# A change to a kernel

A Trainium2 kernel in raw Bass. Each change is traced through the code before it is run; then its result is given, and at the end why.

## The inputs

From the reference program:

~~~python
kernel_name = 'mk_adaln_d1_jaxref_r8_e9b776'
~~~

The reference program's inputs, by name, type and shape:

~~~text
L0_attn_x: float32 [4, 1024, 128]
L0_attn_W_up: float32 [128, 128]
L0_attn_W_v: float32 [128, 128]
L0_attn_W_proj: float32 [128, 128]
L0_attn_identity: float32 [128]
L0_attn_W_scan_raw: float32 [128, 128]
L0_ffn_gate_w: float32 [128, 8]
L0_ffn_w1: float32 [8, 128, 512]
L0_ffn_w2: float32 [8, 512, 128]
L0_c: float32 [4, 128]
L0_wmod: float32 [128, 768]
~~~

## The kernel

This version passes the check below. Parts that the changes do not touch are left out, as marked.

~~~python
from contextlib import ExitStack
import concourse.bass as bass
from concourse import mybir
F32 = mybir.dt.float32
I32 = mybir.dt.int32
ALU = mybir.AluOpType
ACT = mybir.ActivationFunctionType
AX = mybir.AxisListType.X
P = 128
LANES = 4
GROW, GROW_STEPS = (3.4445, -4.7750, 2.0315), 11
POLISH, POLISH_STEPS = (1.875, -1.25, 0.375), 3
POLAR_STEPS = GROW_STEPS + POLISH_STEPS
def adaln_block(nc, x, W_up, W_v, W_proj, identity, W_scan_raw, gate_w, w1, w2, c, wmod, out):
    B, T, C = x.shape
    E, _, F = w1.shape
    J = T // P
    HD = C // LANES
    KEYS = LANES - 1
    FC = F // P
    SCALE = float(HD) ** -0.5
    LEVELS = T.bit_length() - 1
    SPLIT = 2
    STEPS_BESIDE, STEPS_AFTER = 3, 2
    SCATTERS = 4
    assert C == P and J == 8
    SLOTS = 2 * J
    PAIRS = B // 2
    BLOCKS = 2 * SLOTS + E - 1
    MOST = 2 * P * J // P
    CHUNK = 8
    CHUNKS = -(-BLOCKS // CHUNK)
    ZERO_ROWS = 13
    assert BLOCKS % ZERO_ROWS == 0
    order = [(b, n) for pair in range(0, B, 2) for n in range(LEVELS) for b in (pair, pair + 1)]
    SA, CA, GA, SB, CB, GB = range(6)
    with ExitStack() as ctx:
        def sb(name, shape, dt=F32):
            return ctx.enter_context(nc.sbuf_tensor(name, shape, dt))
        def ps(name, shape):
            return ctx.enter_context(nc.psum_tensor(name, shape, F32))
        def sem(name):
            return ctx.enter_context(nc.semaphore(name))
        eye = sb("eye", [P, P])
# ... lines 45 to 55 left out
        ct_silu = sb("ct_silu", [P, B])
        mod = sb("mod", [P, B, 6, C])
        ident_row = sb("ident_row", [P // 2, C])
        ident = sb("ident", [P // 2, J, C])
        lane_sq = sb("lane_sq", [P, J, LANES])
        early_first = sb("early_first", [P, E])
        gram = sb("gram", [P, P])
# ... lines 63 to 70 left out
        q_sb = sb("q_sb", [P, B, J, C])
        v_sb = sb("v_sb", [P, B, J, C])
# ... lines 73 to 77 left out
        terms = sb("terms", [P, J, LANES, KEYS, HD])
# ... lines 79 to 94 left out
        newton = sb("newton", [P, 2, J, LANES])
        root = sb("root", [P, 2, J, LANES])
        sign, size = z[:, 0, 0:B], z[:, 0, B:2 * B]
        zeros = terms[:].rearrange("p j l m d -> p (j l m d)")[:, 0:ZERO_ROWS * C]
        h_t = sb("h_t", [P, J * P])
        stat = sb("stat", [P, B, 8, J])
        logit = sb("logit", [P, 2, SLOTS, E])
        top = sb("top", [P, 2, SLOTS])
        is_top = sb("is_top", [P, 2, SLOTS, E])
        first = sb("first", [P, 2, SLOTS])
        choice = sb("choice", [P, 2, E, SLOTS])
        chosen = sb("chosen", [P, E, SLOTS])
        second = sb("second", [P, 3, SLOTS])
        weight = sb("weight", [P, PAIRS, 2, SLOTS])
        w_out = sb("w_out", [P, B, C])
        upper = sb("upper", [P, P])
        none = sb("none", [P, P])
# ... lines 112 to 119 left out
        over = sb("over", [P, E, MOST])
# ... lines 121 to 127 left out
        row = sb("row", [P, PAIRS, 2, SLOTS], I32)
        passed = sb("passed", [1, BLOCKS, E - 1])
        expert_f = sb("expert_f", [1, BLOCKS])
        expert_of = sb("expert_of", [1, PAIRS, BLOCKS], I32)
        rows_sb = sb("rows_sb", [P, 2, CHUNK, C])
        rows_t = sb("rows_t", [P, 2, P])
        hid = sb("hid", [P, 2, F])
        hid_t = sb("hid_t", [P, 2, FC, P])
        sorted_h = [nc.dram_tensor(f"sorted_h{i}", (BLOCKS * P, C), F32).ap() for i in range(PAIRS)]
        sorted_y = [nc.dram_tensor(f"sorted_y{i}", (BLOCKS * P, C), F32).ap() for i in range(PAIRS)]
        ps_t = ps("ps_t", [P, J * P])
        ps_v = ps("ps_v", [P, J * P])
        ps_h = ps("ps_h", [P, 2, 512])
        ps_y = ps("ps_y", [P, 2, 512])
        weights_in, polar_in, mod_in, x_in, ident_in, experts_in = (
            sem(n) for n in ("weights_in", "polar_in", "mod_in", "x_in", "ident_in", "experts_in"))
        consts = sem("consts")
        dve_const = sem("dve_const")
        ident_ready = sem("ident_ready")
        wt_done, wt_copied = sem("wt_done"), sem("wt_copied")
        silu_exp, silu_ready = sem("silu_exp"), sem("silu_ready")
        mod_done, mod_copied, mod_ready = sem("mod_done"), sem("mod_copied"), sem("mod_ready")
# ... lines 150 to 155 left out
        rows_t_full, rows_t_ready, hid_full, hid_ready = (
            sem("rows_t_full"), sem("rows_t_ready"), sem("hid_full"), sem("hid_ready"))
        hid_t_full, hid_t_ready, y_full, y_ready = (
            sem("hid_t_full"), sem("hid_t_ready"), sem("y_full"), sem("y_ready"))
        zeros_ready, zeroed = sem("zeros_ready"), sem("zeroed")
        rows_in, rows_out = [sem("rows_in0"), sem("rows_in1")], [sem("rows_out0"), sem("rows_out1")]
        scattered = [sem(f"scattered{i}") for i in range(PAIRS)]
        gathered = [sem(f"gathered{b}") for b in range(B)]
        centred_ready, sq_ready, var_ready, var_ln, var_exp, h_ready = (
            sem("centred_ready"), sem("sq_ready"), sem("var_ready"), sem("var_ln"), sem("var_exp"), sem("h_ready"))
        left_in = [sem("left_in0"), sem("left_in1")]
# ... lines 167 to 172 left out
            sem("arg_ready"), sem("guess_ready"), sem("scaled_ready"), sem("half_ready"), sem("state_ready"))
        w_out_ready, qv_ready, scaled2_ready, h2_ready = (
            sem("w_out_ready"), sem("qv_ready"), sem("scaled2_ready"), sem("h2_ready"))
        lead_ready, second_exp, chosen_ready, place_ready = (
            sem("lead_ready"), sem("second_exp"), sem("chosen_ready"), sem("place_ready"))
        final_ready, stored = sem("final_ready"), sem("stored")
        dve_done, act_done, pool_done = sem("dve_done"), sem("act_done"), sem("pool_done")
        T_EARLY, V_EARLY = 3, 2
# ... lines 181 to 185 left out
        def put(position, *item):
            beside.setdefault(position, []).append(item)
        for pair in range(PAIRS):
# ... lines 189 to 221 left out
            else:
                put(at + 5, "scatter", pair, 0, 2 * SLOTS)
                load_at = at + 6
            put(load_at, "load", pair * CHUNKS)
            put(load_at, "load", pair * CHUNKS + 1)
            if pair == 0:
                position = load_at
        last_stage = len(order) - 1
        here = 0
        for i in range(BLOCKS + 3):
            put(position, "step", 0, i)
            here += 1
            if here == (STEPS_BESIDE if position <= last_stage else STEPS_AFTER) and position < load_at - 1:
                position, here = position + 1, 0
        last = load_at
        for i in range(BLOCKS + 3):
            put(last, "step", 1, i)
        for pair in range(PAIRS):
            for b in (2 * pair, 2 * pair + 1):
                put(last + 1 + b, "gather", b)
                put(last + 1 + b, "final", b)
        positions = max(beside) + 1
        h_users = [(("h", b), ("q", b)) for b in range(B)]
        for n in range(positions):
# ... lines 246 to 256 left out
        def run_beside(n, does):
            for kind, *of in beside.get(n, ()):
                if kind in does:
                    does[kind](*of)
        def centre_step(b):
            return 3 * b if b else 0
        def variance_step(b):
            return 3 * b + 1 if b else 1
# ... lines 265 to 268 left out
        LEFT_DMAS = 3
        def left_count(b, level):
            return 16 * LEFT_DMAS * sum(bb % 2 == b % 2 for bb, _ in order[:order.index((b, level)) + 1])
        block = ctx.enter_context(nc.Block())
        @block.sync
        def _(sp):
            sp.dma_start(scan_raw[:], W_scan_raw).then_inc(polar_in, 16)
            sp.dma_start(wmod_sb, wmod).then_inc(mod_in, 16)
            for b in range(B):
                sp.dma_start(x_sb[:, b], x[b].rearrange("(p j) c -> p j c", j=J)).then_inc(x_in, 16)
            sp.dma_start(w1_sb[:], w1.rearrange("e c f -> c e f")).then_inc(experts_in, 16)
            sp.dma_start(w2_sb[:], w2.rearrange("e (k p) c -> p e k c", p=P)).then_inc(experts_in, 16)
            sp.wait_ge(zeros_ready, 1)
            for pair in range(PAIRS):
                for a in range(BLOCKS // ZERO_ROWS):
                    sp.dma_start(sorted_h[pair].rearrange("(p a) c -> p (a c)", p=P)
                                 [:, a * ZERO_ROWS * C:(a + 1) * ZERO_ROWS * C], zeros).then_inc(zeroed, 16)
            sp.wait_ge(ident_ready, 1)
            for n, (b, level) in enumerate(order):
                d = 1 << level
                dst, src, mid = left[:, b % 2], q_sb[:, b], J // 2
                if level == 0:
                    sp.wait_ge(v_free, v_use["q", b] + 1)
                    if b >= 2:
                        sp.wait_ge(state_ready, order.index((b - 2, LEVELS - 1)) + 1)
                if d < J:
                    if level > 0:
                        sp.wait_ge(state_ready, order.index((b, level - 1)) + 1)
                    sp.dma_start(dst[:, d:J], src[:, 0:J - d]).then_inc(left_in[b % 2], 16)
                    sp.dma_start(dst[1:P, 0:d], src[0:P - 1, J - d:J]).then_inc(left_in[b % 2], 16)
                    sp.dma_start(dst[0:1, 0:d], ident[0:1, 0:d]).then_inc(left_in[b % 2], 16)
                else:
                    a = d // J
                    sp.wait_ge(half_ready, order.index((b, level - 1)) + 1)
                    sp.dma_start(dst[a:P, 0:mid], src[0:P - a, 0:mid]).then_inc(left_in[b % 2], 16)
                    sp.wait_ge(state_ready, order.index((b, level - 1)) + 1)
                    sp.dma_start(dst[a:P, mid:J], src[0:P - a, mid:J]).then_inc(left_in[b % 2], 16)
                    sp.dma_start(dst[0:a], ident[0:a]).then_inc(left_in[b % 2], 16)
            for b in range(B):
                sp.wait_ge(final_ready, b + 1)
                sp.dma_start(out[b].rearrange("(p j) c -> p j c", j=J), x_sb[:, b]).then_inc(stored, 16)
            sp.wait_ge(stored, 16 * B)
        @block.gpsimd
        def _(pool):
            nc.gpsimd.memset(eye[:], 0.0).then_inc(pool_done, 1)
            pool.wait_ge(pool_done, 1)
            nc.gpsimd.affine_select(out=eye[:], in_=eye[:], compare_op=ALU.not_equal, fill=1.0, base=0,
                                    pattern=[[-1, P]], channel_multiplier=1).then_inc(consts, 1)
            nc.gpsimd.memset(zeros, 0.0).then_inc(zeros_ready, 1)
            nc.gpsimd.memset(upper[:], 0.0).then_inc(pool_done, 1)
            pool.wait_ge(pool_done, 2)
            nc.gpsimd.affine_select(out=upper[:], in_=upper[:], compare_op=ALU.is_ge, fill=1.0, base=0,
                                    pattern=[[-1, P]], channel_multiplier=1).then_inc(consts, 1)
            nc.gpsimd.iota(many_i[:], [[P, MOST]], base=0, channel_multiplier=0).then_inc(consts, 1)
            nc.gpsimd.iota(block_no_i[:], [[1, BLOCKS]], base=0, channel_multiplier=0).then_inc(consts, 1)
            pool.wait_ge(ident_in, 16)
            nc.gpsimd.tensor_copy(ident[:], ident_row[:].rearrange("p (j c) -> p j c", j=1)
                                  .to_broadcast([P // 2, J, C])).then_inc(ident_ready, 1)
            tt = nc.gpsimd.tensor_tensor
            def differences(n):
                b, level = order[n]
                if level == 0:
                    pool.wait_ge(v_free, v_use["q", b] + 1)
                else:
                    pool.wait_ge(state_ready, order.index((b, level - 1)) + 1)
                if n >= 1:
                    pool.wait_ge(own_prod, n)
                    pool.wait_ge(pool_prod, 2 * n)
                q4 = q_sb[:, b].rearrange("p j (l d) -> p j l d", l=LANES)
                tt(keys[:], q4[:, :, 1:LANES, :], q4[:, :, 0:1, :].to_broadcast([P, J, KEYS, HD]),
                   ALU.subtract).then_inc(keys_ready, 1)
            def products(n):
                b, level = order[n]
                s = b % 2
                pool.wait_ge(left_in[s], left_count(b, level))
                for half in range(2):
                    at = slice(half * J // 2, (half + 1) * J // 2)
                    tt(both[:, s, at], q_sb[:, b, at], left[:, s, at], ALU.add).then_inc(both_ready, 1)
                pool.wait_ge(keys_ready, n + 1)
                if n >= 1:
                    pool.wait_ge(summed, 2 * n)
                l4 = left[:, s].rearrange("p j (l d) -> p j l d", l=LANES)
                tt(prod[:, J // 2:, SPLIT - 1], l4[:, J // 2:, SPLIT - 1:SPLIT, :].to_broadcast([P, J // 2, KEYS, HD]),
                   keys[:, J // 2:], ALU.mult).then_inc(pool_prod, 1)
                for l in range(SPLIT, LANES):
                    last = tt(prod[:, :, l], l4[:, :, l:l + 1, :].to_broadcast([P, J, KEYS, HD]), keys[:], ALU.mult)
                last.then_inc(pool_prod, 1)
            def add_terms(n):
                s = order[n][0] % 2
                pool.wait_ge(terms_ready, n + 1)
                tt(z[:, s].rearrange("p j (l d) -> p j l d", l=LANES), terms[:, :, :, 0], terms[:, :, :, 1],
                   ALU.add).then_inc(pool_sum, 1)
            def finish(n):
                b, level = order[n]
                s = b % 2
                pool.wait_ge(scaled_ready, n + 1)
                for half, ready in ((0, half_ready), (1, state_ready)):
                    at = slice(half * J // 2, (half + 1) * J // 2)
                    tt(q_sb[:, b, at], left[:, s, at], z[:, s, at], ALU.add).then_inc(ready, 1)
            def qv(b):
                pool.wait_ge(state_ready, order.index((b, LEVELS - 1)) + 1)
                tt(q_sb[:, b], q_sb[:, b], v_sb[:, b], ALU.mult).then_inc(qv_ready, 1)
            def shift(b):
                pool.wait_ge(scaled2_ready, b + 1)
                tt(q_sb[:, b], v_sb[:, b], mod[:, b, SB:SB + 1, :].to_broadcast([P, J, C]), ALU.add).then_inc(h2_ready, 1)
            def scatter(pair, start, end):
                if start == 0:
                    pool.wait_ge(place_ready, pair + 1)
                    pool.wait_ge(zeroed, 16 * PAIRS * (BLOCKS // ZERO_ROWS))
                for n in range(start, end):
                    k, i = divmod(n, SLOTS)
                    nc.gpsimd.indirect_dma_start(
                        out=sorted_h[pair], out_offset=bass.IndirectOffsetOnAxis(ap=row[:, pair, k, i:i + 1], axis=0),
                        in_=q_sb[:, 2 * pair + i // J, i % J, :], in_offset=None,
                        bounds_check=BLOCKS * P - 1).then_inc(scattered[pair], 16)
            def gather(b):
                pair = b // 2
                for a in range(2):
                    pool.wait_ge(rows_out[a], 16 * ((CHUNKS * (pair + 1) + 1 - a) // 2))
                for k, dst in ((0, v_sb), (1, q_sb)):
                    for j in range(J):
                        i = (b % 2) * J + j
                        nc.gpsimd.indirect_dma_start(
                            out=dst[:, b, j, :], out_offset=None, in_=sorted_y[pair],
                            in_offset=bass.IndirectOffsetOnAxis(ap=row[:, pair, k, i:i + 1], axis=0),
                            bounds_check=BLOCKS * P - 1).then_inc(gathered[b], 16)
            differences(0)
            products(0)
            differences(1)
            for n in range(positions):
                if n < len(order):
                    add_terms(n)
                    if n + 1 < len(order):
                        products(n + 1)
                    run_beside(n, {"scatter_early": scatter})
                    finish(n)
                    if n + 2 < len(order):
                        differences(n + 2)
                run_beside(n, {"scatter": scatter, "gather": gather, "shift": shift, "qv": qv})
        @block.scalar
        def _(act):
            act.dma_start(ct[:], c.rearrange("b c -> c b"), allow_slow_non_contiguous=True).then_inc(mod_in, 16)
# ... lines 411 to 488 left out
            def square_out(n):
                s = order[n][0] % 2
                act.wait_ge(z_ready, n + 1)
                nc.scalar.activation(z_sq[:, s], z[:, s], ACT.Square, scale=float(HD) ** -0.5).then_inc(zsq_ready, 1)
# ... lines 493 to 510 left out
            def count(pair):
                act.wait_ge(v_full, v_use["count", pair] + 1)
                nc.scalar.activation(counts[:].rearrange("p a n -> p (a n)"), ps_v[:, 0:2 * E * SLOTS],
                                     ACT.Copy).then_inc(v_free, 1)
            def chunk(dram, q):
                first = (q % CHUNKS) * CHUNK
                n = min(CHUNK, BLOCKS - first)
                return (dram[q // CHUNKS][first * P:(first + n) * P].rearrange("(k p) c -> p k c", p=P),
                        rows_sb[:, q % 2, 0:n])
            def load(q):
                if q >= 2:
                    act.wait_ge(rows_out[q % 2], 16 * (q // 2))
                if q % CHUNKS < 2:
                    act.wait_ge(scattered[q // CHUNKS], 16 * 2 * SLOTS)
                src, dst = chunk(sorted_h, q)
                act.dma_start(dst, src).then_inc(rows_in[q % 2], 16)
            def store(q):
                dst, src = chunk(sorted_y, q)
                act.dma_start(dst, src).then_inc(rows_out[q % 2], 16)
            def expert_step(pair, i):
                g = pair * BLOCKS + i
                if i < BLOCKS:
                    act.wait_ge(rows_t_full, g + 1)
                    if g >= 2:
                        act.wait_ge(hid_full, g - 1)
                    nc.scalar.activation(rows_t[:, g % 2], ps_y[:, 0, 0:P], ACT.Copy).then_inc(rows_t_ready, 1)
                if 0 <= i - 1 < BLOCKS:
                    act.wait_ge(hid_full, g)
                    if g >= 3:
                        act.wait_ge(hid_t_full, g - 2)
                    nc.scalar.activation(hid[:, (g - 1) % 2], ps_h[:, 0], ACT.Gelu).then_inc(hid_ready, 1)
                if 0 <= i - 2 < BLOCKS:
                    act.wait_ge(hid_t_full, g - 1)
                    if g >= 4:
                        act.wait_ge(y_full, g - 3)
                    nc.scalar.activation(hid_t[:, g % 2].rearrange("p f t -> p (f t)"), ps_h[:, 1],
                                         ACT.Copy).then_inc(hid_t_ready, 1)
                if 0 <= i - 3 < BLOCKS:
                    act.wait_ge(y_full, g - 2)
                    c, k = divmod(i - 3, CHUNK)
                    q = pair * CHUNKS + c
                    nc.scalar.activation(rows_sb[:, q % 2, k], ps_y[:, 1, 0:C], ACT.Copy).then_inc(y_ready, 1)
                    if k == CHUNK - 1 or i - 3 == BLOCKS - 1:
                        act.wait_ge(y_ready, g - 2)
                        store(q)
                c, k = divmod(i, CHUNK)
                if k == 5 and 2 <= c + 1 < CHUNKS:
                    load(pair * CHUNKS + c + 1)
            for n in range(positions):
                if n == len(order):
                    square_out(n - 1)
# ... lines 562 to 581 left out
        def _(pe):
            def transposes(src, key, ready=None):
                pe.wait_ge(t_free, t_use[key])
                for half in range(2):
                    if ready is not None:
                        pe.wait_ge(*ready[half])
                    for j in range(half * J // 2, (half + 1) * J // 2):
                        last = nc.tensor.transpose(ps_t[:, j * P:(j + 1) * P], src[:, j], eye[:])
                    last.then_inc(t_full, 1)
            def products(src_t, rhs, key, width, t_key):
                pe.wait_ge(v_free, v_use[key])
                for j in range(J):
                    if j % (J // 2) == 0:
                        pe.wait_ge(t_free, t_use[t_key] + j // (J // 2) + 1)
                    last = nc.tensor.matmul(ps_v[:, j * width:(j + 1) * width], src_t[:, j * P:(j + 1) * P], rhs,
                                            start=True, stop=True)
                last.then_inc(v_full, 1)
# ... lines 599 to 664 left out
                products(h_t, w_out[:, b], ("proj", b), C, ("qv", b))
            def gate_products(b):
                pe.wait_ge(h2_ready, b + 1)
                transposes(q_sb[:, b], ("h2", b))
                products(h_t, gate[:], ("gate", b), E, ("h2", b))
            def count(pair):
                pe.wait_ge(chosen_ready, pair + 1)
                pe.wait_ge(v_free, v_use["count", pair])
                each = chosen[:].rearrange("p e i -> p (e i)")
                nc.tensor.matmul(ps_v[:, 0:E * SLOTS], upper[:], each, start=True, stop=True)
                nc.tensor.matmul(ps_v[:, E * SLOTS:2 * E * SLOTS], ones[:], each, start=True,
                                 stop=True).then_inc(v_full, 1)
            def expert(pair, i):
                return nc.tensor.value_load(expert_of[0:1, pair, i:i + 1], min_val=0, max_val=E - 1)
            def expert_step(pair, i):
                g = pair * BLOCKS + i
                if i < BLOCKS:
                    c, k = divmod(i, CHUNK)
                    q = pair * CHUNKS + c
                    if k == 0:
                        pe.wait_ge(rows_in[q % 2], 16 * (q // 2 + 1))
                    if i == 0:
                        pe.wait_ge(place_ready, pair + 1)
                        pe.wait_ge(experts_in, 32)
                    if g >= 1:
                        pe.wait_ge(rows_t_ready, g)
                    nc.tensor.transpose(ps_y[:, 0, 0:P], rows_sb[:, q % 2, k], eye[:]).then_inc(rows_t_full, 1)
                if 0 <= i - 1 < BLOCKS:
                    e = expert(pair, i - 1)
                    pe.wait_ge(rows_t_ready, g)
                    if g >= 2:
                        pe.wait_ge(hid_ready, g - 1)
                    nc.tensor.matmul(ps_h[:, 0], rows_t[:, (g - 1) % 2], w1_sb[:, bass.ds(e, 1), :]
                                     .rearrange("p a f -> p (a f)"), start=True, stop=True).then_inc(hid_full, 1)
                if 0 <= i - 2 < BLOCKS:
                    pe.wait_ge(hid_ready, g - 1)
                    if g >= 3:
                        pe.wait_ge(hid_t_ready, g - 2)
                    for f in range(FC):
                        last = nc.tensor.transpose(ps_h[:, 1, f * P:(f + 1) * P], hid[:, g % 2, f * P:(f + 1) * P],
                                                   eye[:])
                    last.then_inc(hid_t_full, 1)
                if 0 <= i - 3 < BLOCKS:
                    e = expert(pair, i - 3)
                    pe.wait_ge(hid_t_ready, g - 2)
                    if g >= 4:
                        pe.wait_ge(y_ready, g - 3)
                    for f in range(FC):
                        last = nc.tensor.matmul(ps_y[:, 1, 0:C], hid_t[:, (g - 3) % 2, f],
                                                w2_sb[:, bass.ds(e, 1), f, :].rearrange("p a c -> p (a c)"),
                                                start=(f == 0), stop=(f == FC - 1))
                    last.then_inc(y_full, 1)
# ... lines 717 to 723 left out
        def _(dve):
            count = [0]
            def step(ins):
                ins.then_inc(dve_done, 1)
                count[0] += 1
                return count[0]
            def after(n):
                dve.wait_ge(dve_done, n)
# ... lines 732 to 756 left out
            def rows(b, m):
                return mod[:, b, m:m + 1, :].to_broadcast([P, J, C])
            def per_token(a):
                return a.rearrange("p (j c) -> p j c", c=1).to_broadcast([P, J, C])
# ... lines 761 to 793 left out
            def gate_rows():
                for m in (GA, GB):
                    n = step(ts(sign, mod[:, :, m], 0.0, 2.0, ALU.is_ge, ALU.mult))
                    n = step(stt(out=size, in0=mod[:, :, m], scalar=-1.0, in1=mod[:, :, m], op0=ALU.mult, op1=ALU.max))
                    after(n)
                    n = step(ts(size, size, 0.25, None, ALU.max))
                    after(n)
                    n = step(stt(out=mod[:, :, m], in0=sign, scalar=-1.0, in1=size, op0=ALU.add, op1=ALU.mult))
                    after(n)
# ... lines 803 to 832 left out
            gate_rows()
            dve.wait_ge(t_free, 3)
            tt(w_out[:], mod[:, :, GA], w_t[:, 2:3].to_broadcast([P, B, C]), ALU.mult).then_inc(w_out_ready, 1)
            dve.wait_ge(zeroed, 16 * PAIRS * (BLOCKS // ZERO_ROWS))
            def scores(n):
                b, level = order[n]
                s = b % 2
                dve.wait_ge(keys_ready, n + 1)
                dve.wait_ge(left_in[s], left_count(b, level))
                l4 = left[:, s].rearrange("p j (l d) -> p j l d", l=LANES)
                for l in range(SPLIT):
                    h = J // 2 if l == SPLIT - 1 else J
                    last = tt(prod[:, 0:h, l], l4[:, 0:h, l:l + 1, :].to_broadcast([P, h, KEYS, HD]), keys[:, 0:h],
                              ALU.mult)
                last.then_inc(own_prod, 1)
# ... lines 848 to 937 left out
            def weigh(pair):
                dve.wait_ge(second_exp, pair + 1)
                k = step(ts(second[:, 2], second[:, 1], 1.0, None, ALU.add))
                after(k)
                k = step(nc.vector.reciprocal(weight[:, pair, 0], second[:, 2]))
                after(k)
                after(step(tt(weight[:, pair, 1], second[:, 1], weight[:, pair, 0], ALU.mult)))
            def place_rows(pair):
                dve.wait_ge(v_free, v_use["count", pair] + 1)
                k = step(nc.vector.tensor_tensor_scan(run_total[:], counts[:, 1], none[:, 0:E * SLOTS], 0.0, ALU.add,
                                                      ALU.add))
                after(k)
                by_slot = run_total[:].rearrange("p (e i) -> p e i", e=E)
                k = step(nc.vector.tensor_copy(expert_end[:, 1:], by_slot[:, :, SLOTS - 1]))
                flat = place[:].rearrange("p e i -> p (e i)")
                m = step(tt(flat, run_total[:], counts[:, 1], ALU.subtract))
                after(k)
                k = step(tt(expert_count[:], expert_end[:, 1:], expert_end[:, 0:E], ALU.subtract))
                after(m)
                step(tt(flat, flat, counts[:, 0], ALU.add))
                after(k)
                k = step(tt(over[:], expert_count[:].rearrange("p (e n) -> p e n", n=1).to_broadcast([P, E, MOST]),
                            many[:].rearrange("p (e n) -> p e n", e=1).to_broadcast([P, E, MOST]), ALU.is_gt))
                after(k)
                k = step(nc.vector.tensor_reduce(blocks_of[:], over[:], AX, ALU.add))
                after(k)
                k = step(nc.vector.tensor_tensor_scan(blocks_end[:], blocks_of[:], none[:, 0:E], 0.0, ALU.add, ALU.add))
                after(k)
                k = step(tt(blocks_start[:], blocks_end[:], blocks_of[:], ALU.subtract))
                m = step(tt(passed[:], block_no[:].rearrange("p (n e) -> p n e", e=1).to_broadcast([1, BLOCKS, E - 1]),
                            blocks_end[0:1, 0:E - 1].rearrange("p (n e) -> p n e", n=1)
                            .to_broadcast([1, BLOCKS, E - 1]), ALU.is_ge))
                after(k)
                k = step(stt(out=pad[:], in0=blocks_start[:], scalar=float(P), in1=expert_end[:, 0:E], op0=ALU.mult,
                             op1=ALU.subtract))
                after(m)
                m = step(nc.vector.tensor_reduce(expert_f[:], passed[:], AX, ALU.add))
                after(k)
                k = step(tt(place[:], place[:], pad[:].rearrange("p (e i) -> p e i", i=1)
                            .to_broadcast([P, E, SLOTS]), ALU.add))
                after(m)
                step(nc.vector.tensor_copy(expert_of[:, pair], expert_f[:]))
                after(k)
                k = step(tt(masked[:], choice[:], place[:].rearrange("p (a e) i -> p a e i", a=1)
                            .to_broadcast([P, 2, E, SLOTS]), ALU.mult))
                after(k)
                k = step(nc.vector.tensor_reduce(row_f[:], masked[:].rearrange("p a e i -> p a i e"), AX, ALU.add))
                after(k)
                nc.vector.tensor_copy(row[:, pair], row_f[:]).then_inc(place_ready, 1)
            def final(b):
                dve.wait_ge(gathered[b], 16 * 2 * J)
                step(tt(v_sb[:, b], v_sb[:, b], per_token(weight[:, b // 2, 0, b % 2 * J:(b % 2 + 1) * J]), ALU.mult))
                k = step(tt(q_sb[:, b], q_sb[:, b], per_token(weight[:, b // 2, 1, b % 2 * J:(b % 2 + 1) * J]), ALU.mult))
                after(k)
                k = step(tt(v_sb[:, b], v_sb[:, b], q_sb[:, b], ALU.add))
                after(k)
                k = step(tt(v_sb[:, b], v_sb[:, b], rows(b, GB), ALU.mult))
                after(k)
                tt(x_sb[:, b], v_sb[:, b], x_sb[:, b], ALU.add).then_inc(final_ready, 1)
# ... lines 997 to 1015 left out
_INS = ['L0_attn_x', 'L0_attn_W_up', 'L0_attn_W_v', 'L0_attn_W_proj', 'L0_attn_identity', 'L0_attn_W_scan_raw',
        'L0_ffn_gate_w', 'L0_ffn_w1', 'L0_ffn_w2', 'L0_c', 'L0_wmod']
_OUTS = [((4, 1024, 128), 'float32')]
def kernel(**inputs):
# ... lines 1020 to 1025 left out
    for name in _INS:
        a = _np.ascontiguousarray(inputs[name])
        arrays[f"in_{name}_dram"] = a
        args.append(nc.dram_tensor(f"in_{name}_dram", a.shape, _mybir.dt.from_np(a.dtype), kind="ExternalInput").ap())
    for i, (shape, dtype) in enumerate(_OUTS):
        dt = _mybir.dt.from_np(_np.dtype(dtype))
        args.append(nc.dram_tensor(f"out_{i}_dram", shape, dt, kind="ExternalOutput").ap())
# ... lines 1033 to 1037 left out
~~~

## The check

Each version is built for the chip and then run in the instruction-level simulator with its race detector on. The run must end, and the outputs must be finite and agree with the reference within bounds. A version can fail by a data race, a semaphore race, a deadlock, NaN or inf, wrong values, a read of memory that it has not written, or a refusal by the build. The simulator fills memory that was never written with NaN and refuses most reads of bytes that still belong to an earlier tile. The race detector takes semaphore waits and drains, with what follows from them, as order. Queue order serves between TensorE's matmuls and transposes, except in the row-tile case below; on another engine it does not order a compute instruction's write after an earlier compute instruction's read, whatever the distance. It also counts as data races, when nothing orders them, two engines on one PSUM bank and 32-partition quadrant, reads included; two matmuls from different row tiles of one tiling mode into one bank and quadrant; and two Pool instructions in which different Q7 cores both read or both write the same 16 partitions, the cores being counted from each operand's start partition. A wait on an engine's compute instruction covers its earlier compute instructions. Most reads of SBUF or PSUM bytes last written under another tensor's name are refused, padding included.

## Change 1, to the kernel above

~~~diff
--- before.py
+++ after.py
@@ -28,10 +28,12 @@
     PAIRS = B // 2
     BLOCKS = 2 * SLOTS + E - 1
     MOST = 2 * P * J // P
-    CHUNK = 8
+    CHUNK, BUFFERS = 4, 4
     CHUNKS = -(-BLOCKS // CHUNK)
-    ZERO_ROWS = 13
-    assert BLOCKS % ZERO_ROWS == 0
+    WIDE = C + 2
+    BACK_ROWS = 2 * SLOTS * P
+    EMPTY_BLOCKS = -(-BLOCKS // 2)
+    assert EMPTY_BLOCKS > BUFFERS * CHUNK
     order = [(b, n) for pair in range(0, B, 2) for n in range(LEVELS) for b in (pair, pair + 1)]
     SA, CA, GA, SB, CB, GB = range(6)
     with ExitStack() as ctx:
@@ -56,7 +58,7 @@
         ct_silu = sb("ct_silu", [P, B])
         mod = sb("mod", [P, B, 6, C])
         ident_row = sb("ident_row", [P // 2, C])
-        ident = sb("ident", [P // 2, J, C])
+        ident = ident_row[:].rearrange("p (j c) -> p j c", j=1).to_broadcast([P // 2, J, C])
         lane_sq = sb("lane_sq", [P, J, LANES])
         early_first = sb("early_first", [P, E])
         gram = sb("gram", [P, P])
@@ -95,7 +97,8 @@
         newton = sb("newton", [P, 2, J, LANES])
         root = sb("root", [P, 2, J, LANES])
         sign, size = z[:, 0, 0:B], z[:, 0, B:2 * B]
-        zeros = terms[:].rearrange("p j l m d -> p (j l m d)")[:, 0:ZERO_ROWS * C]
+        empty = terms[:].rearrange("p j l m d -> p (j l m d)")[:, 0:EMPTY_BLOCKS * WIDE].rearrange(
+            "p (a c) -> p a c", c=WIDE)
         h_t = sb("h_t", [P, J * P])
         stat = sb("stat", [P, B, 8, J])
         logit = sb("logit", [P, 2, SLOTS, E])
@@ -105,7 +108,6 @@
         choice = sb("choice", [P, 2, E, SLOTS])
         chosen = sb("chosen", [P, E, SLOTS])
         second = sb("second", [P, 3, SLOTS])
-        weight = sb("weight", [P, PAIRS, 2, SLOTS])
         w_out = sb("w_out", [P, B, C])
         upper = sb("upper", [P, P])
         none = sb("none", [P, P])
@@ -129,12 +131,17 @@
         passed = sb("passed", [1, BLOCKS, E - 1])
         expert_f = sb("expert_f", [1, BLOCKS])
         expert_of = sb("expert_of", [1, PAIRS, BLOCKS], I32)
-        rows_sb = sb("rows_sb", [P, 2, CHUNK, C])
+        rows_sb = sb("rows_sb", [P, BUFFERS, CHUNK, WIDE])
+        back_row = sb("back_row", [P, BUFFERS, CHUNK], I32)
         rows_t = sb("rows_t", [P, 2, P])
         hid = sb("hid", [P, 2, F])
         hid_t = sb("hid_t", [P, 2, FC, P])
-        sorted_h = [nc.dram_tensor(f"sorted_h{i}", (BLOCKS * P, C), F32).ap() for i in range(PAIRS)]
-        sorted_y = [nc.dram_tensor(f"sorted_y{i}", (BLOCKS * P, C), F32).ap() for i in range(PAIRS)]
+        sorted_h = [nc.dram_tensor(f"sorted_h{i}", (BLOCKS * P, WIDE), F32).ap() for i in range(PAIRS)]
+        back_y = [nc.dram_tensor(f"back_y{i}", (BACK_ROWS + EMPTY_BLOCKS * P, C), F32).ap() for i in range(PAIRS)]
+        h2 = sb("h2", [P, SLOTS, WIDE])
+        tags = sb("tags", [P, 2, SLOTS, 2])
+        tag_i = sb("tag_i", [P, 2, SLOTS], I32)
+        spare_i = sb("spare_i", [P, EMPTY_BLOCKS], I32)
         ps_t = ps("ps_t", [P, J * P])
         ps_v = ps("ps_v", [P, J * P])
         ps_h = ps("ps_h", [P, 2, 512])
@@ -143,7 +150,6 @@
             sem(n) for n in ("weights_in", "polar_in", "mod_in", "x_in", "ident_in", "experts_in"))
         consts = sem("consts")
         dve_const = sem("dve_const")
-        ident_ready = sem("ident_ready")
         wt_done, wt_copied = sem("wt_done"), sem("wt_copied")
         silu_exp, silu_ready = sem("silu_exp"), sem("silu_ready")
         mod_done, mod_copied, mod_ready = sem("mod_done"), sem("mod_copied"), sem("mod_ready")
@@ -157,10 +163,11 @@
             sem("rows_t_full"), sem("rows_t_ready"), sem("hid_full"), sem("hid_ready"))
         hid_t_full, hid_t_ready, y_full, y_ready = (
             sem("hid_t_full"), sem("hid_t_ready"), sem("y_full"), sem("y_ready"))
-        zeros_ready, zeroed = sem("zeros_ready"), sem("zeroed")
-        rows_in, rows_out = [sem("rows_in0"), sem("rows_in1")], [sem("rows_out0"), sem("rows_out1")]
-        scattered = [sem(f"scattered{i}") for i in range(PAIRS)]
-        gathered = [sem(f"gathered{b}") for b in range(B)]
+        empty_ready, emptied, tagged = sem("empty_ready"), sem("emptied"), sem("tagged")
+        rows_in = [sem(f"rows_in{i}") for i in range(BUFFERS)]
+        rows_back = [sem(f"rows_back{i}") for i in range(BUFFERS)]
+        scattered = [sem(f"scattered{b}") for b in range(B)]
+        back_in = [sem(f"back_in{b}") for b in range(B)]
         centred_ready, sq_ready, var_ready, var_ln, var_exp, h_ready = (
             sem("centred_ready"), sem("sq_ready"), sem("var_ready"), sem("var_ln"), sem("var_exp"), sem("h_ready"))
         left_in = [sem("left_in0"), sem("left_in1")]
@@ -173,8 +180,9 @@
             sem("arg_ready"), sem("guess_ready"), sem("scaled_ready"), sem("half_ready"), sem("state_ready"))
         w_out_ready, qv_ready, scaled2_ready, h2_ready = (
             sem("w_out_ready"), sem("qv_ready"), sem("scaled2_ready"), sem("h2_ready"))
-        lead_ready, second_exp, chosen_ready, place_ready = (
-            sem("lead_ready"), sem("second_exp"), sem("chosen_ready"), sem("place_ready"))
+        lead_ready, second_exp, chosen_ready, place_ready, weight_ready, back_row_ready = (
+            sem("lead_ready"), sem("second_exp"), sem("chosen_ready"), sem("place_ready"), sem("weight_ready"),
+            sem("back_row_ready"))
         final_ready, stored = sem("final_ready"), sem("stored")
         dve_done, act_done, pool_done = sem("dve_done"), sem("act_done"), sem("pool_done")
         T_EARLY, V_EARLY = 3, 2
@@ -222,24 +230,26 @@
             else:
                 put(at + 5, "scatter", pair, 0, 2 * SLOTS)
                 load_at = at + 6
-            put(load_at, "load", pair * CHUNKS)
-            put(load_at, "load", pair * CHUNKS + 1)
+            for q in range(pair * CHUNKS, pair * CHUNKS + BUFFERS):
+                put(load_at, "load", q)
             if pair == 0:
                 position = load_at
         last_stage = len(order) - 1
+        def put_step(position, pair, i, here):
+            put(position, "step", pair, i)
+            if i >= 3:
+                put(position, "back_early" if here < 2 and position <= last_stage else "back", pair, i - 3)
         here = 0
         for i in range(BLOCKS + 3):
-            put(position, "step", 0, i)
+            put_step(position, 0, i, here)
             here += 1
-            if here == (STEPS_BESIDE if position <= last_stage else STEPS_AFTER) and position < load_at - 1:
+            while here >= (STEPS_BESIDE if position <= last_stage else STEPS_AFTER) and position < load_at - 1:
                 position, here = position + 1, 0
         last = load_at
         for i in range(BLOCKS + 3):
-            put(last, "step", 1, i)
-        for pair in range(PAIRS):
-            for b in (2 * pair, 2 * pair + 1):
-                put(last + 1 + b, "gather", b)
-                put(last + 1 + b, "final", b)
+            put_step(last, 1, i, i)
+        for b in range(B):
+            put(last + (0 if b < 2 else 1), "final", b)
         positions = max(beside) + 1
         h_users = [(("h", b), ("q", b)) for b in range(B)]
         for n in range(positions):
@@ -269,6 +279,13 @@
         LEFT_DMAS = 3
         def left_count(b, level):
             return 16 * LEFT_DMAS * sum(bb % 2 == b % 2 for bb, _ in order[:order.index((b, level)) + 1])
+        def chunk_blocks(q):
+            return min(CHUNK, BLOCKS - q % CHUNKS * CHUNK)
+        def back_count(q):
+            return 16 * sum(chunk_blocks(r) for r in range(q % BUFFERS, q + 1, BUFFERS))
+        def in_chunk(pair, i):
+            q = pair * CHUNKS + i // CHUNK
+            return q, q % BUFFERS, i % CHUNK
         block = ctx.enter_context(nc.Block())
         @block.sync
         def _(sp):
@@ -278,12 +295,13 @@
                 sp.dma_start(x_sb[:, b], x[b].rearrange("(p j) c -> p j c", j=J)).then_inc(x_in, 16)
             sp.dma_start(w1_sb[:], w1.rearrange("e c f -> c e f")).then_inc(experts_in, 16)
             sp.dma_start(w2_sb[:], w2.rearrange("e (k p) c -> p e k c", p=P)).then_inc(experts_in, 16)
-            sp.wait_ge(zeros_ready, 1)
+            sp.wait_ge(empty_ready, 1)
             for pair in range(PAIRS):
-                for a in range(BLOCKS // ZERO_ROWS):
-                    sp.dma_start(sorted_h[pair].rearrange("(p a) c -> p (a c)", p=P)
-                                 [:, a * ZERO_ROWS * C:(a + 1) * ZERO_ROWS * C], zeros).then_inc(zeroed, 16)
-            sp.wait_ge(ident_ready, 1)
+                for a in range(0, BLOCKS, EMPTY_BLOCKS):
+                    n = min(EMPTY_BLOCKS, BLOCKS - a)
+                    sp.dma_start(sorted_h[pair].rearrange("(a p) c -> p a c", p=P)[:, a:a + n],
+                                 empty[:, 0:n]).then_inc(emptied, 16)
+            sp.wait_ge(ident_in, 16)
             for n, (b, level) in enumerate(order):
                 d = 1 << level
                 dst, src, mid = left[:, b % 2], q_sb[:, b], J // 2
@@ -305,6 +323,14 @@
                     sp.dma_start(dst[a:P, mid:J], src[0:P - a, mid:J]).then_inc(left_in[b % 2], 16)
                     sp.dma_start(dst[0:a], ident[0:a]).then_inc(left_in[b % 2], 16)
             for b in range(B):
+                if b % 2 == 0:
+                    for q in range((b // 2 + 1) * CHUNKS - BUFFERS, (b // 2 + 1) * CHUNKS):
+                        sp.wait_ge(rows_back[q % BUFFERS], back_count(q))
+                for k, dst in enumerate((v_sb, q_sb)):
+                    start = (b % 2 * 2 + k) * J * P
+                    sp.dma_start(dst[:, b], back_y[b // 2][start:start + J * P]
+                                 .rearrange("(p j) c -> p j c", j=J)).then_inc(back_in[b], 16)
+            for b in range(B):
                 sp.wait_ge(final_ready, b + 1)
                 sp.dma_start(out[b].rearrange("(p j) c -> p j c", j=J), x_sb[:, b]).then_inc(stored, 16)
             sp.wait_ge(stored, 16 * B)
@@ -314,16 +340,20 @@
             pool.wait_ge(pool_done, 1)
             nc.gpsimd.affine_select(out=eye[:], in_=eye[:], compare_op=ALU.not_equal, fill=1.0, base=0,
                                     pattern=[[-1, P]], channel_multiplier=1).then_inc(consts, 1)
-            nc.gpsimd.memset(zeros, 0.0).then_inc(zeros_ready, 1)
+            nc.gpsimd.memset(empty, 0.0).then_inc(tagged, 1)
+            nc.gpsimd.iota(spare_i[:], [[P, EMPTY_BLOCKS]], base=BACK_ROWS, channel_multiplier=1).then_inc(tagged, 1)
+            for k in range(2):
+                nc.gpsimd.iota(tag_i[:, k], [[2 * J * P, 2], [1, J]], base=k * J * P,
+                               channel_multiplier=J).then_inc(tagged, 1)
+            pool.wait_ge(tagged, 4)
+            nc.gpsimd.tensor_copy(empty[:, :, C], spare_i[:]).then_inc(empty_ready, 1)
+            nc.gpsimd.tensor_copy(tags[:, :, :, 0], tag_i[:]).then_inc(tagged, 1)
             nc.gpsimd.memset(upper[:], 0.0).then_inc(pool_done, 1)
             pool.wait_ge(pool_done, 2)
             nc.gpsimd.affine_select(out=upper[:], in_=upper[:], compare_op=ALU.is_ge, fill=1.0, base=0,
                                     pattern=[[-1, P]], channel_multiplier=1).then_inc(consts, 1)
             nc.gpsimd.iota(many_i[:], [[P, MOST]], base=0, channel_multiplier=0).then_inc(consts, 1)
             nc.gpsimd.iota(block_no_i[:], [[1, BLOCKS]], base=0, channel_multiplier=0).then_inc(consts, 1)
-            pool.wait_ge(ident_in, 16)
-            nc.gpsimd.tensor_copy(ident[:], ident_row[:].rearrange("p (j c) -> p j c", j=1)
-                                  .to_broadcast([P // 2, J, C])).then_inc(ident_ready, 1)
             tt = nc.gpsimd.tensor_tensor
             def differences(n):
                 b, level = order[n]
@@ -369,29 +399,42 @@
                 pool.wait_ge(state_ready, order.index((b, LEVELS - 1)) + 1)
                 tt(q_sb[:, b], q_sb[:, b], v_sb[:, b], ALU.mult).then_inc(qv_ready, 1)
             def shift(b):
+                s = b % 2
                 pool.wait_ge(scaled2_ready, b + 1)
-                tt(q_sb[:, b], v_sb[:, b], mod[:, b, SB:SB + 1, :].to_broadcast([P, J, C]), ALU.add).then_inc(h2_ready, 1)
+                if b >= 2:
+                    pool.wait_ge(scattered[b - 2], 16 * 2 * J)
+                tt(h2[:, s * J:(s + 1) * J, 0:C], v_sb[:, b], mod[:, b, SB:SB + 1, :].to_broadcast([P, J, C]),
+                   ALU.add).then_inc(h2_ready, 1)
+            tag_count = [5]
             def scatter(pair, start, end):
                 if start == 0:
                     pool.wait_ge(place_ready, pair + 1)
-                    pool.wait_ge(zeroed, 16 * PAIRS * (BLOCKS // ZERO_ROWS))
+                    pool.wait_ge(weight_ready, pair + 1)
+                    pool.wait_ge(emptied, 16 * PAIRS * 2)
                 for n in range(start, end):
                     k, i = divmod(n, SLOTS)
+                    b = 2 * pair + i // J
+                    if i % J == 0:
+                        if k == 1:
+                            pool.wait_ge(scattered[b], 16 * J)
+                        nc.gpsimd.tensor_copy(h2[:, i:i + J, C:], tags[:, k, i:i + J]).then_inc(tagged, 1)
+                        tag_count[0] += 1
+                        pool.wait_ge(tagged, tag_count[0])
                     nc.gpsimd.indirect_dma_start(
                         out=sorted_h[pair], out_offset=bass.IndirectOffsetOnAxis(ap=row[:, pair, k, i:i + 1], axis=0),
-                        in_=q_sb[:, 2 * pair + i // J, i % J, :], in_offset=None,
-                        bounds_check=BLOCKS * P - 1).then_inc(scattered[pair], 16)
-            def gather(b):
-                pair = b // 2
-                for a in range(2):
-                    pool.wait_ge(rows_out[a], 16 * ((CHUNKS * (pair + 1) + 1 - a) // 2))
-                for k, dst in ((0, v_sb), (1, q_sb)):
-                    for j in range(J):
-                        i = (b % 2) * J + j
-                        nc.gpsimd.indirect_dma_start(
-                            out=dst[:, b, j, :], out_offset=None, in_=sorted_y[pair],
-                            in_offset=bass.IndirectOffsetOnAxis(ap=row[:, pair, k, i:i + 1], axis=0),
-                            bounds_check=BLOCKS * P - 1).then_inc(gathered[b], 16)
+                        in_=h2[:, i, :], in_offset=None, bounds_check=BLOCKS * P - 1).then_inc(scattered[b], 16)
+            def back(pair, i):
+                q, buf, k = in_chunk(pair, i)
+                n = chunk_blocks(q)
+                if k == 0:
+                    pool.wait_ge(rows_in[buf], 16 * (q // BUFFERS + 1))
+                    nc.gpsimd.tensor_copy(back_row[:, buf, 0:n], rows_sb[:, buf, 0:n, C]).then_inc(back_row_ready, 1)
+                    pool.wait_ge(back_row_ready, q + 1)
+                pool.wait_ge(y_ready, pair * BLOCKS + i + 1)
+                nc.gpsimd.indirect_dma_start(
+                    out=back_y[pair], out_offset=bass.IndirectOffsetOnAxis(ap=back_row[:, buf, k:k + 1], axis=0),
+                    in_=rows_sb[:, buf, k, 0:C], in_offset=None,
+                    bounds_check=BACK_ROWS + EMPTY_BLOCKS * P - 1).then_inc(rows_back[buf], 16)
             differences(0)
             products(0)
             differences(1)
@@ -400,11 +443,11 @@
                     add_terms(n)
                     if n + 1 < len(order):
                         products(n + 1)
-                    run_beside(n, {"scatter_early": scatter})
+                    run_beside(n, {"scatter_early": scatter, "back_early": back})
                     finish(n)
                     if n + 2 < len(order):
                         differences(n + 2)
-                run_beside(n, {"scatter": scatter, "gather": gather, "shift": shift, "qv": qv})
+                run_beside(n, {"scatter": scatter, "back": back, "shift": shift, "qv": qv})
         @block.scalar
         def _(act):
             act.dma_start(ct[:], c.rearrange("b c -> c b"), allow_slow_non_contiguous=True).then_inc(mod_in, 16)
@@ -512,21 +555,16 @@
                 act.wait_ge(v_full, v_use["count", pair] + 1)
                 nc.scalar.activation(counts[:].rearrange("p a n -> p (a n)"), ps_v[:, 0:2 * E * SLOTS],
                                      ACT.Copy).then_inc(v_free, 1)
-            def chunk(dram, q):
-                first = (q % CHUNKS) * CHUNK
-                n = min(CHUNK, BLOCKS - first)
-                return (dram[q // CHUNKS][first * P:(first + n) * P].rearrange("(k p) c -> p k c", p=P),
-                        rows_sb[:, q % 2, 0:n])
             def load(q):
-                if q >= 2:
-                    act.wait_ge(rows_out[q % 2], 16 * (q // 2))
-                if q % CHUNKS < 2:
-                    act.wait_ge(scattered[q // CHUNKS], 16 * 2 * SLOTS)
-                src, dst = chunk(sorted_h, q)
-                act.dma_start(dst, src).then_inc(rows_in[q % 2], 16)
-            def store(q):
-                dst, src = chunk(sorted_y, q)
-                act.dma_start(dst, src).then_inc(rows_out[q % 2], 16)
+                pair, c = divmod(q, CHUNKS)
+                if q >= BUFFERS:
+                    act.wait_ge(rows_back[q % BUFFERS], back_count(q - BUFFERS))
+                if c == 0:
+                    for b in (2 * pair, 2 * pair + 1):
+                        act.wait_ge(scattered[b], 16 * 2 * J)
+                n = chunk_blocks(q)
+                act.dma_start(rows_sb[:, q % BUFFERS, 0:n], sorted_h[pair][c * CHUNK * P:(c * CHUNK + n) * P]
+                              .rearrange("(k p) c -> p k c", p=P)).then_inc(rows_in[q % BUFFERS], 16)
             def expert_step(pair, i):
                 g = pair * BLOCKS + i
                 if i < BLOCKS:
@@ -547,15 +585,11 @@
                                          ACT.Copy).then_inc(hid_t_ready, 1)
                 if 0 <= i - 3 < BLOCKS:
                     act.wait_ge(y_full, g - 2)
-                    c, k = divmod(i - 3, CHUNK)
-                    q = pair * CHUNKS + c
-                    nc.scalar.activation(rows_sb[:, q % 2, k], ps_y[:, 1, 0:C], ACT.Copy).then_inc(y_ready, 1)
-                    if k == CHUNK - 1 or i - 3 == BLOCKS - 1:
-                        act.wait_ge(y_ready, g - 2)
-                        store(q)
-                c, k = divmod(i, CHUNK)
-                if k == 5 and 2 <= c + 1 < CHUNKS:
-                    load(pair * CHUNKS + c + 1)
+                    _, buf, k = in_chunk(pair, i - 3)
+                    nc.scalar.activation(rows_sb[:, buf, k, 0:C], ps_y[:, 1, 0:C], ACT.Copy,
+                                         scale=rows_sb[:, buf, k, C + 1:C + 2]).then_inc(y_ready, 1)
+                if i % CHUNK == 1 and BUFFERS <= i // CHUNK + 1 < CHUNKS:
+                    load(pair * CHUNKS + i // CHUNK + 1)
             for n in range(positions):
                 if n == len(order):
                     square_out(n - 1)
@@ -665,7 +699,7 @@
                 products(h_t, w_out[:, b], ("proj", b), C, ("qv", b))
             def gate_products(b):
                 pe.wait_ge(h2_ready, b + 1)
-                transposes(q_sb[:, b], ("h2", b))
+                transposes(h2[:, b % 2 * J:(b % 2 + 1) * J, 0:C], ("h2", b))
                 products(h_t, gate[:], ("gate", b), E, ("h2", b))
             def count(pair):
                 pe.wait_ge(chosen_ready, pair + 1)
@@ -679,16 +713,15 @@
             def expert_step(pair, i):
                 g = pair * BLOCKS + i
                 if i < BLOCKS:
-                    c, k = divmod(i, CHUNK)
-                    q = pair * CHUNKS + c
+                    q, buf, k = in_chunk(pair, i)
                     if k == 0:
-                        pe.wait_ge(rows_in[q % 2], 16 * (q // 2 + 1))
+                        pe.wait_ge(rows_in[buf], 16 * (q // BUFFERS + 1))
                     if i == 0:
                         pe.wait_ge(place_ready, pair + 1)
                         pe.wait_ge(experts_in, 32)
                     if g >= 1:
                         pe.wait_ge(rows_t_ready, g)
-                    nc.tensor.transpose(ps_y[:, 0, 0:P], rows_sb[:, q % 2, k], eye[:]).then_inc(rows_t_full, 1)
+                    nc.tensor.transpose(ps_y[:, 0, 0:P], rows_sb[:, buf, k, 0:C], eye[:]).then_inc(rows_t_full, 1)
                 if 0 <= i - 1 < BLOCKS:
                     e = expert(pair, i - 1)
                     pe.wait_ge(rows_t_ready, g)
@@ -833,7 +866,7 @@
             gate_rows()
             dve.wait_ge(t_free, 3)
             tt(w_out[:], mod[:, :, GA], w_t[:, 2:3].to_broadcast([P, B, C]), ALU.mult).then_inc(w_out_ready, 1)
-            dve.wait_ge(zeroed, 16 * PAIRS * (BLOCKS // ZERO_ROWS))
+            dve.wait_ge(emptied, 16 * PAIRS * 2)
             def scores(n):
                 b, level = order[n]
                 s = b % 2
@@ -939,9 +972,9 @@
                 dve.wait_ge(second_exp, pair + 1)
                 k = step(ts(second[:, 2], second[:, 1], 1.0, None, ALU.add))
                 after(k)
-                k = step(nc.vector.reciprocal(weight[:, pair, 0], second[:, 2]))
-                after(k)
-                after(step(tt(weight[:, pair, 1], second[:, 1], weight[:, pair, 0], ALU.mult)))
+                k = step(nc.vector.reciprocal(tags[:, 0, :, 1], second[:, 2]))
+                after(k)
+                tt(tags[:, 1, :, 1], second[:, 1], tags[:, 0, :, 1], ALU.mult).then_inc(weight_ready, 1)
             def place_rows(pair):
                 dve.wait_ge(v_free, v_use["count", pair] + 1)
                 k = step(nc.vector.tensor_tensor_scan(run_total[:], counts[:, 1], none[:, 0:E * SLOTS], 0.0, ALU.add,
@@ -985,10 +1018,7 @@
                 after(k)
                 nc.vector.tensor_copy(row[:, pair], row_f[:]).then_inc(place_ready, 1)
             def final(b):
-                dve.wait_ge(gathered[b], 16 * 2 * J)
-                step(tt(v_sb[:, b], v_sb[:, b], per_token(weight[:, b // 2, 0, b % 2 * J:(b % 2 + 1) * J]), ALU.mult))
-                k = step(tt(q_sb[:, b], q_sb[:, b], per_token(weight[:, b // 2, 1, b % 2 * J:(b % 2 + 1) * J]), ALU.mult))
-                after(k)
+                dve.wait_ge(back_in[b], 16 * 2)
                 k = step(tt(v_sb[:, b], v_sb[:, b], q_sb[:, b], ALU.add))
                 after(k)
                 k = step(tt(v_sb[:, b], v_sb[:, b], rows(b, GB), ALU.mult))
~~~

### Trace

**1. The hunks, in order.**
- Constants: CHUNK=4, BUFFERS=4. The assert of the old version, 13 | 31+E, gives E=8 for the experts (the next E is 21), so BLOCKS=39, CHUNKS=10, EMPTY_BLOCKS=20, WIDE=130, BACK_ROWS=4096.
- `ident` becomes a step-0 view of `ident_row`; `empty` is a view of `terms`; `weight` goes away.
- `rows_sb` becomes [128,4,4,130]. New: `back_row`, `h2`, `tags`, `tag_i`, `spare_i`, DRAM `back_y` of 6656 rows; `sorted_h` rows widen to 130.
- Semaphores: `emptied`, `tagged`, four `rows_in`, four `rows_back`, `scattered` and `back_in` per batch, `weight_ready`, `back_row_ready`.
- Schedule: `put_step` adds `back`/`back_early`; finals move.
- SP: empty fills, `ident_in` wait, reads of `back_y`.
- Pool: tag setup, `shift` into `h2`, tagged scatter, `back` replaces `gather`.
- ACT: loads, scaled copy, no store. PE: transposes from `h2` and `rows_sb[..., 0:C]`. DVE: weights into `tags`, shorter `final`.

**2. Setup on Pool.** `tagged` reaches 1 (memset), 2 (spare iota), 4 (two tag iotas); `pool.wait_ge(tagged, 4)` precedes both copies. The copy into `empty[:, :, C]` therefore follows the memset, and `empty_ready` releases SP. The `tags` copy makes 5, which is what `tag_count = [5]` says. `terms` has 8·4·3·32=3072 words per partition and `empty` needs 2600, so it fits. Spare numbers run from 4096 to 4096+19·128+127=6655, the last row of `back_y`. The iota output `tag_i[:, k]` has 16 elements against a 2×8 pattern: equal counts.

**3. Fills.** `range(0, 39, 20)` gives 0 and 20, with n=20 and 19. Four DMAs give 64 = `16 * PAIRS * 2`. DVE waits for 64 before its stage work with `terms`, and Pool before scattering. Every row of `sorted_h` is written, with zero data, spare row and weight 0. Then 0 rows through the experts give finite values, scaled by 0.

**4. `ident` view.** The largest slice is a=512/8=64 partitions, equal to P//2. A DMA source may repeat, as the Trainium skill says of broadcasts. SP waits `ident_in` 16, the count Pool used to wait on. The bytes are then `ident_row`'s own.

**5. Tag values against the read back.** `tag_i[p, k, half, j]` = 2048·half + 1024·k + 8p + j. SP reads from `(b % 2 * 2 + k) * 1024` with row 8p+j. For b=1, k=1: start 3072 = 2048+1024. All 4096 rows are covered once, so no row is read unwritten. Float holds these integers exactly.

**6. Scatter.** Per batch: eight DMAs at k=0, then `wait_ge(scattered[b], 128)`, then new tags, then eight more to 256. Only the k=0 DMAs can make 128. Does the tag copy see `tags[..., 0]`? The `pool_done` 2 wait covers the earlier copy. Does it see the weights? `weight_ready` pair+1 is waited at start 0. Each copy is awaited by `tagged` 6, 7 and so on before its DMAs, which also covers `shift`. Does `shift(2)` overwrite `h2` too soon? It waits `scattered[0]` 256, and those scatters follow `place_ready`, hence gate transposes of that half.

**7. Does `weigh(1)` overwrite `tags[..., 1]` while pair 0's copies read it?** Its `second_exp` depends on the gate logits of b=2 and 3, hence on `h2_ready` from `shift(3)`, which waits `scattered[1]` 256 after both earlier copies. Part of that chain (`choose`, `exponential`) is left out; the `logit` shape [P,2,16,E] and data flow support it. The dropped `after` leaves `second[:,1]` read without its own wait, but the next write there, ACT's in `exponential` of pair 1, waits for `lead_ready`, which a later DVE instruction raises and which covers the earlier instruction.

**8. Is weigh always ahead of the Pool wait?** The positions of weigh and scatter are in omitted schedule lines. If DVE met weigh only after a stage needing Pool's `finish`, this would hang. The printed lines do not decide it.

**9. Buffers.** `back_count`: chunk 0 gives 64; chunk 8 gives 192; chunk 9, three blocks, gives 176 on buffer 1; chunks 6 and 7 give 128. Load q=10 uses buffer 2 and waits 128, made by chunks 2 and 6. Its `rows_in` is 16·(10//4+1)=48, the third load there. q=13 waits 176. No increment of a later chunk can arrive before its load's wait. Load trigger: i=13 loads chunk 4, i=33 chunk 9; i=37 gives 10 and stops. The first four come from the puts.

**10. Can ACT and Pool lock each other?** At i=13 ACT waits for blocks 0..3, whose y come from steps 3..6, two positions back in pair 0. In pair 1, all at `last`, ACT reaches step 6 first and Pool only runs `back`. `back_early` sits before `finish(n)` and waits for the first two steps of position n; whether ACT and PE reach those without needing `finish(n)` depends on left-out loop parts. The `here < 2` split keeps the third step after `finish`, but the closing line is not printed.

**11. `back` data.** Rows are loaded, `back_row` copied and awaited by q+1 (one per chunk, in order), then `y_ready` pair·39+i+1 is the block's own copy. The `back_row` copy touches column C only, while ACT writes 0:C and reads C+1: disjoint bytes. ACT sees column C+1 because `y_full` follows PE's `rows_in` wait. The scale is a [128,1] SBUF pointer, which the Trainium skill's ScalarE page allows for ACTIVATE.

**12. Do blocks a and a+20 race on one spare row?** Block a is in chunk c, block a+20 in c+5. Load c+4 waits all of chunk c's `rows_back`; ACT issues load c+5 after that, and `back` waits for its `rows_in`. Blocks a and a+20 are therefore ordered. Within a block, indices are distinct.

**13. Read back and final.** SP waits chunks 6..9, whose counts include every earlier chunk of the four buffers. `v_sb` and `q_sb` of pair 0 are last needed before scattering. SP has issued all its `left` DMAs by then. `back_in` is 32; `final(0)` at `last` needs pair 0 only. Stores follow after pair 1's reads.

**14. Space.** Removed 4096+256+8192=12544 bytes; added 8320+64+8320+256+128+80=17168. Growth is 4624 bytes; the total cannot be formed.

**15. Weighing.** No printed line yields a fault. The riskiest new access is the shared spare row of blocks a and a+20, closed by `act.wait_ge(rows_back[q % BUFFERS], back_count(q - BUFFERS))`. The remaining risk is a hang from the unseen positions of weigh and the expert steps. The forecast is a pass.

Verdict before the run: it passes the check (chance of passing: 75 in 100).

### Result

The version passed the check.

## Why change 1 passed

A near version failed with a data race:

~~~text
RaceCondition: Single-core race (core 0)
WRITE(back_y0) without proper synchronization with prior op WRITE(back_y0) that updates rows_back1 to 16, but this WRITE only waited on rows_back1 >= 0. Both are SDMA packets (numbered per (queue, engine) ring, over the whole run, in the order their producers registered them): prior is packet #36 on SWDGE queue 0 (qPoolDynamic) engine 9; current is packet #40 on SWDGE queue 0 (qPoolDynamic) engine 9: same ring (engine 9), but no packet from #36 up to (not including) #40 carries DMB or WB, and a bit on the later packet itself orders nothing before it. Remedy: DMB or WB on the earlier packet (or [cut]
[cut]
~~~

From that version to this one (the hunks that bear on the fault; 4 others are left out):

~~~diff
--- before.py
+++ after.py
@@ -33,6 +33,6 @@
     WIDE = C + 2
     BACK_ROWS = 2 * SLOTS * P
-    ZERO_ROWS = 13
-    assert BLOCKS % ZERO_ROWS == 0
+    EMPTY_BLOCKS = -(-BLOCKS // 2)
+    assert EMPTY_BLOCKS > BUFFERS * CHUNK
     order = [(b, n) for pair in range(0, B, 2) for n in range(LEVELS) for b in (pair, pair + 1)]
     SA, CA, GA, SB, CB, GB = range(6)
@@ -138,9 +138,9 @@
         hid_t = sb("hid_t", [P, 2, FC, P])
         sorted_h = [nc.dram_tensor(f"sorted_h{i}", (BLOCKS * P, WIDE), F32).ap() for i in range(PAIRS)]
-        back_y = [nc.dram_tensor(f"back_y{i}", (BACK_ROWS + P, C), F32).ap() for i in range(PAIRS)]
+        back_y = [nc.dram_tensor(f"back_y{i}", (BACK_ROWS + EMPTY_BLOCKS * P, C), F32).ap() for i in range(PAIRS)]
         h2 = sb("h2", [P, SLOTS, WIDE])
         tags = sb("tags", [P, 2, SLOTS, 2])
         tag_i = sb("tag_i", [P, 2, SLOTS], I32)
-        spare_i = sb("spare_i", [P, ZERO_ROWS], I32)
+        spare_i = sb("spare_i", [P, EMPTY_BLOCKS], I32)
         ps_t = ps("ps_t", [P, J * P])
         ps_v = ps("ps_v", [P, J * P])
@@ -341,5 +342,5 @@
                                     pattern=[[-1, P]], channel_multiplier=1).then_inc(consts, 1)
             nc.gpsimd.memset(empty, 0.0).then_inc(tagged, 1)
-            nc.gpsimd.iota(spare_i[:], [[0, ZERO_ROWS]], base=BACK_ROWS, channel_multiplier=1).then_inc(tagged, 1)
+            nc.gpsimd.iota(spare_i[:], [[P, EMPTY_BLOCKS]], base=BACK_ROWS, channel_multiplier=1).then_inc(tagged, 1)
             for k in range(2):
                 nc.gpsimd.iota(tag_i[:, k], [[2 * J * P, 2], [1, J]], base=k * J * P,
@@ -434,5 +435,5 @@
                     out=back_y[pair], out_offset=bass.IndirectOffsetOnAxis(ap=back_row[:, buf, k:k + 1], axis=0),
                     in_=rows_sb[:, buf, k, 0:C], in_offset=None,
-                    bounds_check=BACK_ROWS + P - 1).then_inc(rows_back[buf], 16)
+                    bounds_check=BACK_ROWS + EMPTY_BLOCKS * P - 1).then_inc(rows_back[buf], 16)
             differences(0)
             products(0)
~~~

The easiest place to break is the padding: every unused row of `sorted_h` carries a spare row number, and `back` scatters to it in `back_y`. Now `[[P, EMPTY_BLOCKS]]` gives block a the rows 4096+128·(a mod 20)+p, so only blocks a and a+20 share rows. They lie five chunks apart. `load` for chunk c+4 waits `rows_back[q % BUFFERS]` at `back_count(q - BUFFERS)`, which covers all of chunk c; the load of c+5 is issued after it on ACT, and `back` waits for its `rows_in`. `assert EMPTY_BLOCKS > BUFFERS * CHUNK`, 20 > 16, states that distance.

In the near version `[[0, ZERO_ROWS]]` gave every block the same 128 spare rows. The message shows two writes of `back_y0` on one ring, the earlier taking `rows_back1` to 16, which is the first block of chunk 1 (block 4). The later had waited only on `rows_back1 >= 0`, which is no wait. It lies four packets on, #40 against #36. If each DMA puts one packet on this ring, the 32 scatters of pair 0 take #0 to #31, so #36 is block 4 and #40 is block 8, the first of chunk 2. Nothing makes the writes of chunk 2 wait for those of chunk 1: with four buffers, the first load that waits on `rows_back` is that of chunk 4.

The deciding rule is in the message and in the Trainium skill's DMA page: sharing an engine and queue does not order two DMAs. The message also names barrier bits on the packets, but the order that a kernel author has is the completion semaphore. SP reads only rows 0 to 4095, so by the code the contested bytes are never read; a chip run is not run.

The trace in hindsight. The forecast was right. Step 12 decided it: it paired blocks a and a+20 and closed them with the `rows_back` wait, the very place where the near version failed. Recounted: 2600 of 3072 words in `terms`, last spare row 6655, `emptied` 64, `back_count` 192 and 176, growth 4624 bytes.

Steps 8 and 10 rested on left-out schedule and loop lines, and step 7 partly on `choose` and `exponential`. The pass settles the possible hang, from the positions of weigh and of `back_early`, for this build and simulator run.

To carry over. When padding rows of an indirect scatter share dummy destinations, find which DMAs name the same dummy row and check that a completion wait lies between them, even if nobody reads that row.
